# A change to a kernel

A Trainium2 kernel in raw Bass. Each change is traced through the code before it is run; then its result is given, and at the end why.

## The inputs

From the reference program:

~~~python
kernel_name = 'mk_vit_tower_d2_tok_img1024_r4_e45bf7'
~~~

The reference program's inputs, by name, type and shape:

~~~text
x: float32 [32, 3, 96, 96]
L0_tok_W_lin: float32 [256, 768]
L0_tok_b_lin: float32 [256]
L0_tok_class_token: float32 [1, 1, 256]
L0_tok_position_embeddings: float32 [1, 37, 256]
L0_attn_wq: float32 [16, 64, 256]
L0_attn_wk: float32 [16, 64, 256]
L0_attn_wv: float32 [16, 64, 256]
L0_attn_wo: float32 [256, 1024]
L0_ffn_w1: float32 [256, 1024]
L0_ffn_b1: float32 [1024]
L0_ffn_w2: float32 [1024, 256]
L0_ffn_b2: float32 [256]
L1_attn_Wq: float32 [256, 1024]
L1_attn_Wk: float32 [256, 1024]
L1_attn_Wv: float32 [256, 1024]
L1_attn_Wo: float32 [1024, 256]
L1_attn_bo: float32 [256]
L1_ffn_gate_weight: float32 [8, 256]
L1_ffn_w1: float32 [8, 1024, 256]
L1_ffn_b1: float32 [8, 1024]
L1_ffn_w2: float32 [8, 256, 1024]
L1_ffn_b2: float32 [8, 256]
~~~

## The kernel

This version passes the check below. Parts that the changes do not touch are left out, as marked.

~~~python
from contextlib import ExitStack
import concourse.bass as bass
from concourse import mybir
F32 = mybir.dt.float32
F32R = mybir.dt.float32r
BF16 = mybir.dt.bfloat16
I32 = mybir.dt.int32
ALU = mybir.AluOpType
ACT = mybir.ActivationFunctionType
AX_X = mybir.AxisListType.X
P = 128
B, C, IMG, PATCH = 32, 3, 96, 16
SIDE = IMG // PATCH
TOK = SIDE * SIDE + 1
D = 256
KD = D // P
KF = C * PATCH * PATCH // P
HEADS, DH = 16, 64
HD = HEADS * DH
KO = HD // P
FF = 1024
KH = FF // P
E = 8
TOPK = 4 * 256 * 6
NLOG = B * TOK * E
GI = 3
GW = GI * TOK + 1
MASK_ROWS = TOK + GI
# ... lines 29 to 48 stand in the diff
LAST = [max(u for u in range(NUNIT) if UNITS[u][0] == c) for c in range(NC)]
# ... lines 50 to 52 left out
LN_WHOLE = ((0, 0), (1, NC - 1), (2, 0), (3, NC - 1))
# ... lines 54 to 61 left out
BL = 32
# ... lines 63 to 70 left out
S_B2M = S_B1M + E * KH
# ... lines 72 to 80 stand in the diff
            return ctx.enter_context(nc.sbuf_tensor(name, shape, dt))
        def sem(name):
            return ctx.enter_context(nc.semaphore(name))
        h = sb("h", [P, KD, T])
# ... lines 85 to 93 stand in the diff
        probsT = sb("probsT", [P, 2, QH * GW])
        xc = sb("xc", [P, KD, CW])
        sq = sb("sq", [P, KD, CW])
        rs = sb("rs", [P, CW])
# ... lines 98 to 104 stand in the diff
        pick = sb("pick", [P, E], F32R)
        ident = sb("ident", [P, P])
# ... lines 107 to 118 left out
        kth = sb("kth", [P, 1])
        found = sb("found", [P, 1], I32)
# ... lines 121 to 128 stand in the diff
        BS = [bank["S0"], bank["S1"]]
        BT = [bank["T0"], bank["T1"]]
        BO = [bank["O0"], bank["O1"]]
        BH = BD + BS
        BF = BS + BD
        BJ = BD + [BO[1]]
# ... lines 135 to 142 stand in the diff
        w_in = sem("w_in")
# ... lines 144 to 154 left out
        b1_ready = sem("b1_ready")
        emb_mm = sem("emb_mm")
        h_set = sem("h_set")
        ln_mean = [sem(f"ln_mean{n}") for n in range(4)]
        ln_xc = [sem(f"ln_xc{n}") for n in range(4)]
        ln_sum = [sem(f"ln_sum{n}") for n in range(4)]
# ... lines 161 to 165 left out
        ln_out = [sem(f"ln_out{n}") for n in range(4)]
        qk_mm = [sem(f"qk_mm{n}") for n in range(2)]
        qk_act = [sem(f"qk_act{n}") for n in range(2)]
        v_mm = [sem(f"v_mm{n}") for n in range(2)]
# ... lines 170 to 180 left out
        out_mm = [sem(f"out_mm{n}") for n in range(2)]
        h_attn = [sem(f"h_attn{n}") for n in range(2)]
        ff1_mm = sem("ff1_mm")
        ff_t = sem("ff_t")
# ... lines 185 to 195 left out
        ff2_ev = sem("ff2_ev")
        h_ff = sem("h_ff")
        lt_mm = sem("lt_mm")
        lt_out = sem("lt_out")
# ... lines 200 to 208 left out
        m1_mm = sem("m1_mm")
# ... lines 210 to 212 left out
        m2_mm = sem("m2_mm")
# ... lines 214 to 220 stand in the diff
        W2_FF = FIRST_W + 5
# ... lines 222 to 227 left out
        def piece_split(i):
            if i >= LATE_W:
                return (dve_split, i - LATE_W + 1 - past(i))
# ... lines 231 to 246 stand in the diff
            if i == V_ATTN0:
                return w2f[:, :]
            return raw[:, ring(i) % 2, 0:piece_size(i)]
        def landed(eng, i):
            if i == V_ATTN0:
                eng.wait_ge(v0_in, 16)
            elif 2 <= i <= 4:
                eng.wait_ge(patch_in[i - 2], 16)
# ... lines 255 to 257 left out
        def w_half(t, k):
# ... lines 259 to 279 stand in the diff
            return wslot[:, slot(j), k, :].rearrange("p (a n) -> p a n", n=width)
# ... lines 281 to 284 left out
        def cols(g):
            return slice(g * GW, g * GW + NTOK[g])
        def packed(g):
# ... lines 288 to 315 stand in the diff
            c, dc = j // KD, j % KD
            a, w = MCHUNKS[c]
            pool.wait_ge(gb_act, PLACE[0, c] + 1)
            pool.wait_ge(m_y, j + 1)
            y = moe_y0(j)[:, 0:w]
# ... lines 321 to 346 stand in the diff
            return sum((n, k) not in LN_WHOLE for k in range(c + 1))
# ... lines 348 to 352 left out
        def place_in_half(u):
            c, half, g = UNITS[u]
            return GROUPS[c].index(g), len(GROUPS[c])
        def qk_blocks(u):
            if u >= NUNIT:
                return []
            c, half, g = UNITS[u]
# ... lines 360 to 373 left out
        def ln_due(l, u):
            if not 0 <= u < NUNIT:
                return None
            c, half, g = UNITS[u]
# ... lines 378 to 392 left out
        def out_bank(l, i):
            return BT[0] if (l, i) == (0, KD * NC - 1) else job_bank("out", i)
        def job_bank_free(l, kind, i):
# ... lines 396 to 403 stand in the diff
            half, k = i // 8 % 2, i % 8
            return KO * (k // QH) + QH * half + k % QH
        block = ctx.enter_context(nc.Block())
        @block.sync
        def _(sp):
            for i in range(NPIECE):
                if i == V_ATTN0:
                    sp.dma_start(w2f[:, :], weights[i - FIRST_W]).then_inc(v0_in, 16)
# ... lines 412 to 417 stand in the diff
                    sp.wait_ge(*piece_split(RING[ring(i) - 2]))
# ... lines 419 to 431 stand in the diff
                    dst, src = w_half(dst, 1), w_half(src, 1)
# ... lines 433 to 437 left out
                sp.dma_start(dst, src).then_inc(patch_in[i - 2] if 2 <= i <= 4 else raw_in[ring(i) % 2], 16)
                if i == 1:
                    sp.dma_start(prm[:, :], small).then_inc(small_in, 16)
# ... lines 441 to 452 stand in the diff
            nc.gpsimd.memset(c_eps[:, :], EPS).then_inc(consts, 1)
# ... lines 454 to 464 left out
            def normalise(l):
                for q in range(2 * NUNIT):
                    nt, k = NTOK[UNITS[q // 2][2]], QH * (q % 4)
# ... lines 468 to 472 left out
                split(i)
# ... lines 474 to 482 stand in the diff
        def split_products(pe, psum, w, xs, n, last_sem, between=None, first=True):
# ... lines 484 to 490 left out
                    between()
# ... lines 492 to 507 stand in the diff
                if last:
                    mm.then_inc(emb_mm, 1)
            def embed(c, dc):
                if dc == 0:
                    pe.wait_ge(*piece_split(1 + c))
                pe.wait_ge(h_set, KD * (c - 1) + dc + 1)
                embed_part(c, dc, range(KF), True, True)
            NORMED = [h_set, h_attn[0], h_ff, h_attn[1]]
# ... lines 516 to 522 stand in the diff
                if not whole:
                    pe.matmul(BLN[:, 0:w], mean_w[:, :], sq[:, 0, 0:w], start=True,
                              stop=True).then_inc(ln_mean[n], 1)
                    return
                for k in range(KD):
                    mm = pe.matmul(BLN[:, 0:w], mean_w[:, :], h[:, k, a:a + w],
                                   start=(k == 0), stop=(k == KD - 1))
                mm.then_inc(ln_mean[n], 1)
            def variance(n, c):
                a, w = span(n, c)
                whole = (n, c) in LN_WHOLE
                pe.wait_ge(*((ln_sq[n], c + 1) if whole else (ln_sum2[n], halves(n, c))))
                if not whole:
                    pe.matmul(BLN[:, 0:w], mean_w[:, :], sq[:, 0, 0:w], start=True,
                              stop=True).then_inc(ln_var[n], 1)
                    return
                for k in range(KD):
# ... lines 540 to 546 stand in the diff
                    pe.wait_ge(params, 6)
                pe.wait_ge(ln_out[3], c + 1)
                split_products(pe, ROUTER_BANK[c][0:GROWS, 0:w],
                               lambda i: [gateR[:, k, i, :] for k in range(2)],
                               lambda i: normed(i, slice(a, a + w)), KD, lt_mm)
            def turn_logits(c):
                pe.wait_ge(lt_out, max(c, 1) + 1)
                for g in TURNED[c]:
                    mm = pe.transpose(BT[0][0:NTOK[g], g * E:(g + 1) * E], logT[0:E, packed(g)], ident[0:E, 0:E])
# ... lines 556 to 564 stand in the diff
                    pe.wait_ge(s_exp[0], 2 * QH * NUNIT)
# ... lines 566 to 569 left out
                elif s >= 4:
                    pe.wait_ge(ff_t, s - 3)
                pe.matmul(BF[s % 4][:, 0:w], b1r[:, m * P:(m + 1) * P], one_r[:, 0:1].to_broadcast([P, w]), start=True, stop=False)
                split_products(pe, BF[s % 4][:, 0:w],
# ... lines 574 to 580 stand in the diff
                    pe.wait_ge(h_attn[0], KD * NC)
                else:
                    pe.wait_ge(ff2_ev, KD * (c - 1) + dc + 1)
                w2 = w2f[:, :].rearrange("p (a n) -> p a n", n=D)
                for i in range(KH):
                    mm = pe.matmul(BO[dc][:, 0:w], w2[:, i, dc * P:(dc + 1) * P],
                                   work[:, KH * (c % 2) + i, 0:w], start=(i == 0), stop=(i == KH - 1))
                mm.then_inc(ff2_mm, 1)
            def attention(l, n):
# ... lines 590 to 597 left out
                def project_qk(i):
# ... lines 599 to 602 left out
                    if i % 16 == 0:
                        pe.wait_ge(ln_out[n], c + 1)
# ... lines 605 to 610 left out
                def project_v(u):
                    c, half, g = UNITS[u]
# ... lines 613 to 619 left out
                def scores(u):
# ... lines 621 to 627 stand in the diff
                        pe.wait_ge(s_max[l], 2 * QH * u)
# ... lines 629 to 636 left out
                def transposes(q):
                    nt = NTOK[UNITS[q // 2][2]]
# ... lines 639 to 660 left out
                def project_out(c, dc):
# ... lines 662 to 667 left out
                    else:
# ... lines 669 to 675 stand in the diff
                    blocks, due = qk_blocks(u), out_due(u)
# ... lines 677 to 714 left out
                    if due is not None:
# ... lines 716 to 723 stand in the diff
                        variance(*ln_due(l, u - 1))
# ... lines 725 to 733 left out
# ... lines 734 to 763 stand in the diff
                pe.matmul(BT[1][:, 0:1], mean_w[:, :], count[:, i % 2:i % 2 + 1], start=True,
                          stop=True).then_inc(cnt_mm, 1)
            def moe_up(e, c):
                a, w = MCHUNKS[c]
# ... lines 768 to 796 stand in the diff
# ... lines 797 to 799 left out
            def spread_gate(i):
# ... lines 801 to 807 left out
                pe.matmul(BT[i % 2][:, 0:w], pick[:, e:e + 1].to_broadcast([P, P]), gateT[:, a:a + w],
# ... lines 809 to 815 stand in the diff
                for dc in range(KD):
                    if j >= 1:
                        pe.wait_ge(m_y, KD * (j - 1) + dc + 1)
# ... lines 819 to 829 stand in the diff
                    moe_down(*steps[n - 1])
            moe_down(*steps[-1])
        @block.scalar
        def _(act):
# ... lines 834 to 851 left out
            def square(n, c):
                w = span(n, c)[1]
                act.wait_ge(ln_xc[n], c + 1)
                if before(n, c):
                    n0, c0 = before(n, c)
                    act.wait_ge(ln_var[n0], c0 + 1)
                nc.scalar.activation(sq[:, :, 0:w], xc[:, :, 0:w], ACT.Square).then_inc(ln_sq[n], 1)
            def inv_root(n, c):
                w = span(n, c)[1]
                act.wait_ge(ln_var[n], c + 1)
                if before(n, c):
                    n0, c0 = before(n, c)
                    act.wait_ge(ln_out[n0], c0 + 1)
                nc.scalar.activation(rt[:, 0:w], BLN[:, 0:w], ACT.Ln,
                                     bias=c_eps[:, 0:1]).then_inc(ln_ln[n], 1)
                act.wait_ge(ln_ln[n], c + 1)
                nc.scalar.activation(rs[:, 0:w], rt[:, 0:w], ACT.Exp, scale=-0.5).then_inc(ln_rs[n], 1)
# ... lines 869 to 920 left out
# ... lines 921 to 931 stand in the diff
# ... lines 932 to 938 left out
            for p in range(NP):
                ff_knots(p)
                if p + 1 < NP:
# ... lines 942 to 951 stand in the diff
                if p == 3 * KH // 2:
                    square(2, 0)
# ... lines 954 to 970 stand in the diff
                if e >= 1 and e + 1 < E and c in (1, 2) and m == 0:
                    high_part(FIRST_W + W_MOE + 2 * e + 1 + c)
                act.wait_ge(m1_mm, s + 1)
# ... lines 974 to 978 left out
                if s // KH >= 2:
                    act.wait_ge(m2_mm, KD * (s // KH - 1))
# ... lines 981 to 985 left out
        def _(dve):
# ... lines 987 to 997 left out
            def low_quarter(i, k):
# ... lines 999 to 1001 left out
                nc.vector.tensor_tensor(low[:, sl], piece_raw(i)[:, sl], high.bitcast(F32)[:, sl],
# ... lines 1003 to 1011 stand in the diff
                        addT[:, dc:dc + 1, :].to_broadcast([P, ni, TOK]), ALU.add)
                ins.then_inc(h_set, 1)
            def center(n, c):
                a, w = span(n, c)
                dve.wait_ge(ln_mean[n], c + 1)
                if before(n, c):
                    n0, c0 = before(n, c)
                    dve.wait_ge(ln_out[n0], c0 + 1)
                mean = BLN[:, 0:w].rearrange("p (a n) -> p a n", a=1).to_broadcast([P, KD, w])
                nc.vector.tensor_tensor(xc[:, :, 0:w], h[:, :, a:a + w], mean,
# ... lines 1022 to 1028 stand in the diff
                                        ALU.add).then_inc(ln_sum[n], 1)
# ... lines 1030 to 1041 left out
            def apply(n, c, root):
# ... lines 1043 to 1048 left out
                nc.vector.tensor_tensor(xn[:, 1, :, a:a + w], x2, xn[:, 0, :, a:a + w].bitcast(F32),
                                        ALU.subtract).then_inc(ln_out[n], 1)
            def finish(n, c):
                apply(n, c, newton(n, c))
# ... lines 1053 to 1077 left out
            low_part(2)
# ... lines 1079 to 1105 stand in the diff
                low = b1r[BL:BL + 1, :]
                nc.vector.tensor_tensor(low, b1row[BL:BL + 1, :], low.bitcast(F32), ALU.subtract).then_inc(b1_ready, 1)
# ... lines 1108 to 1116 stand in the diff
                for row in (0, DH):
# ... lines 1118 to 1124 left out
            def attention(l):
                def move_v(u):
                    c, half, g = UNITS[u]
                    dve.wait_ge(v_mm[l], u + 1)
# ... lines 1129 to 1131 left out
                def row_max(q):
# ... lines 1133 to 1139 stand in the diff
                        k = QH * (q % 4) + i
                        nc.vector.tensor_tensor_reduce(
                            probs[0:nt, q % 4, i * GW:i * GW + nt], BS[q % 2][0:nt, i * GW:i * GW + nt],
                            maska[0:nt, l, 0:nt], -1.0, BIG, ALU.add, ALU.min,
                            negmax[0:nt, k:k + 1]).then_inc(s_max[l], 1)
                def invert_sums(q):
                    nt, k = NTOK[UNITS[q // 2][2]], QH * (q % 4)
                    dve.wait_ge(s_exp[l], QH * (q + 1))
                    nc.vector.reciprocal(rsum[0:nt, k:k + QH], sums[0:nt, k:k + QH]).then_inc(s_inv[l], 1)
                def move_t(q):
                    nt = NTOK[UNITS[q // 2][2]]
# ... lines 1151 to 1275 left out
            def ff_round(p):
# ... lines 1277 to 1279 left out
                if c >= 2:
# ... lines 1281 to 1289 stand in the diff
                nc.vector.scalar_tensor_tensor(h[:, dc, a:a + w], t, MAGIC_Y, h[:, dc, a:a + w], ALU.subtract,
                                               ALU.add).then_inc(h_ff, 1)
                dve.wait_ge(h_ff, KD * c + dc + 1)
            add_out = attention(0)
            for p in range(1, NP + 2):
# ... lines 1295 to 1308 left out
                    low_quarter(FIRST_W + 6, 3)
# ... lines 1310 to 1318 stand in the diff
                    ff_out1(p // 4 - 2, 1)
# ... lines 1320 to 1335 stand in the diff
            dve.wait_ge(dve_line, last)
# ... lines 1337 to 1373 left out
            def gate_high():
                dve.wait_ge(gt_gate, 1)
                nc.vector.tensor_copy(gateT[0:GROWS, 0:TC], logT).then_inc(gt_high, 1)
            def gate_low():
                dve.wait_ge(gt_high, 1)
# ... lines 1379 to 1385 stand in the diff
                                        ALU.subtract).then_inc(m_hid, 1)
            def moe_out(e, c):
                for dc in range(KD):
# ... lines 1389 to 1395 stand in the diff
                                            prm[:, S_B2M + dc * E:S_B2M + dc * E + 1], None,
# ... lines 1397 to 1414 stand in the diff
                    if c == 2 and m < SPLITS:
                        low_quarter(FIRST_W + W_MOE + 2 * e + 3, m)
                if m % 2 == 0 and 1 <= n <= 4 and s > KH:
# ... lines 1418 to 1424 stand in the diff
                    search(0)
# ... lines 1426 to 1435 left out
                if n == 5 and m == 3:
# ... lines 1437 to 1443 stand in the diff
def layout(i):
# ... lines 1445 to 1490 left out
~~~

## The check

Each version is built for the chip and then run in the instruction-level simulator with its race detector on. The run must end, and the outputs must be finite and agree with the reference within bounds. A version can fail by a data race, a semaphore race, a deadlock, NaN or inf, wrong values, a read of memory that it has not written, or a refusal by the build. The simulator fills memory that was never written with NaN and refuses most reads of bytes that still belong to an earlier tile.

## Change 1, to the kernel above

~~~diff
--- before.py
+++ after.py
@@ -29,20 +29,32 @@
 NG = -(-B // GI)
 NTOK = [min(GI, B - g * GI) * TOK for g in range(NG)]
 T = (NG - 1) * GW + NTOK[-1]
-GC = 3
+GC = 4
 CW = GC * GW
 NC = -(-NG // GC)
 CHUNKS = [(c * CW, min(CW, T - c * CW)) for c in range(NC)]
+EG = 3
+EW = EG * GW
+EC = -(-NG // EG)
+ECHUNKS = [(c * EW, min(EW, T - c * EW)) for c in range(EC)]
+EGROUPS = [list(range(c * EG, min((c + 1) * EG, NG))) for c in range(EC)]
+FC = 4
+FCUT = [0, 298, 596, 896, T]
+FCHUNKS = [(FCUT[c], FCUT[c + 1] - FCUT[c]) for c in range(FC)]
+FW = max(w for a, w in FCHUNKS)
+MC = 4
 GROWS = DH + E
 TC = B * TOK
-MW = 2 * -(-TC // (2 * NC))
-MCHUNKS = [(c * MW, min(MW, TC - c * MW)) for c in range(NC)]
+MW = 2 * -(-TC // (2 * MC))
+MCHUNKS = [(c * MW, min(MW, TC - c * MW)) for c in range(MC)]
 TM = GI * TOK
 GROUPS = [list(range(c * GC, min((c + 1) * GC, NG))) for c in range(NC)]
 PACKED = [(GROUPS[c][0] * TM, sum(NTOK[g] for g in GROUPS[c])) for c in range(NC)]
 RCUT = [a // 2 * 2 for a, w in PACKED] + [TC]
 RCHUNKS = [(RCUT[c], RCUT[c + 1] - RCUT[c]) for c in range(NC)]
 TURNED = [[g for g in range(NG) if RCUT[c] < g * TM + NTOK[g] <= RCUT[c + 1]] for c in range(NC)]
+def covering(cuts, end):
+    return next(i for i, (a, w) in enumerate(cuts) if a + w >= end) + 1
 QH = 4
 UNITS = [(c, half, g) for c in range(NC) for half in range(2) for g in GROUPS[c]]
 NUNIT = len(UNITS)
@@ -72,9 +84,11 @@
 S_GATE = S_B2M + KD * E
 S_END = S_GATE + KD * E
 SPLITS = 4
-NP = KH * NC // 2
+NP = KH * FC // 2
 PIECE = KD * 1024
 WSLOTS = 4
+HALVES = 3
+WW = FW + FW // 2
 def vit_tower(nc, x, w_lin, weights, small, ident_in, mask_in, b1_in, out):
     with ExitStack() as ctx:
         def sb(name, shape, dt=F32):
@@ -85,9 +99,8 @@
         xn = sb("xn", [P, 2, KD, T], F32R)
         wslot = sb("wslot", [P, WSLOTS, 2, PIECE], F32R)
         raw = sb("raw", [P, 2, PIECE])
-        hid = sb("hid", [P, 2, 2, KH * CW], F32R)
-        work = sb("work", [P, HEADS, CW])
-        ffs = sb("ffs", [P, 6, CW])
+        hid = sb("hid", [P, HALVES * 2 * QH * CW], F32R)
+        work = sb("work", [P, HEADS, WW])
         w2f = sb("w2f", [P, PIECE])
         vbuf = sb("vbuf", [P, 2, HD])
         probs = sb("probs", [P, 4, QH * GW])
@@ -98,7 +111,7 @@
         rt = sb("rt", [P, CW])
         prm = sb("prm", [P, S_END])
         addT = sb("addT", [P, KD, TOK])
-        gateT = sb("gateT", [P, NG * GW], F32R)
+        gateT = sb("gateT", [P, TC], F32R)
         b1r = gateT[:, 0:FF]
         gateR = gateT[:, 0:2 * KD * GROWS].rearrange("p (a k e) -> p a k e", a=2, k=KD)
         one_r = sb("one_r", [P, 1], F32R)
@@ -121,8 +134,8 @@
         tryb = sb("tryb", [P, 1], I32)
         newb = sb("newb", [P, 1], I32)
         logits, keys, below = (probsT[:, 0, i * NG * E:(i + 1) * NG * E] for i in range(3))
-        logT = ffs[0:GROWS, :, :].rearrange("p s n -> p (s n)")[:, 0:TC]
-        b1row = ffs[0:BL + 1, :, :].rearrange("p s n -> p (s n)")[:, 0:FF]
+        logT = w2f[0:GROWS, 0:TC]
+        b1row = w2f[0:BL + 1, 0:FF]
         bank = {n: ctx.enter_context(nc.psum_tensor(n, [P, 512], F32))
                 for n in ("D0", "D1", "S0", "S1", "T0", "T1", "O0", "O1")}
         BD = [bank["D0"], bank["D1"]]
@@ -135,8 +148,9 @@
         BLN = BT[1]
         small_in = sem("small_in")
         mats_in = sem("mats_in")
+        b1_landed = sem("b1_landed")
         raw_in = [sem("raw_in0"), sem("raw_in1")]
-        patch_in = [sem(f"patch_in{n}") for n in range(NC - 1)]
+        patch_in = [sem(f"patch_in{n}") for n in range(EC - 1)]
         high_ready = sem("high_ready")
         x0_in = sem("x0_in")
         v0_in = sem("v0_in")
@@ -214,7 +228,7 @@
         m_y = sem("m_y")
         h_moe = sem("h_moe")
         stored = sem("stored")
-        FIRST_W = 1 + NC
+        FIRST_W = 1 + EC
         NSTART = FIRST_W + 2
         LATE_W = FIRST_W + 4
         NPIECE = FIRST_W + len(weights)
@@ -231,16 +245,18 @@
             return (start_split, i + 1) if i < NSTART else (pool_split, i - NSTART + 1)
         def slot(j):
             return (j if j < 6 else j + 3) % WSLOTS
+        def embed_in(slot, k):
+            return hid[:, (2 * slot + k) * KF * EW:(2 * slot + k + 1) * KF * EW]
         def piece_place(i):
             if i == 0:
                 return [wslot[:, WSLOTS - 1, k, 0:KF * D] for k in range(2)]
             if i < FIRST_W:
                 c = i - 1
-                return [hid[:, c % 2, k, 0:KF * CHUNKS[c][1]] for k in range(2)]
+                return [embed_in(c % 2, k)[:, 0:KF * ECHUNKS[c][1]] for k in range(2)]
             return [wslot[:, slot(i - FIRST_W), k, :] for k in range(2)]
         def piece_raw(i):
             if 2 <= i <= 3:
-                n = KF * CW
+                n = KF * EW
                 return work[:, :, :].rearrange("p m n -> p (m n)")[:, (i - 2) * n:(i - 2) * n + piece_size(i)]
             if i == 4:
                 return vbuf[:, :, :].rearrange("p s n -> p (s n)")[:, 0:piece_size(i)]
@@ -259,21 +275,21 @@
             n = KF * D // 2
             return t[:, k * n:(k + 1) * n]
         def x0_half(t, k):
-            n = KF * CHUNKS[0][1] // 2
+            n = KF * ECHUNKS[0][1] // 2
             return t[:, k * n:(k + 1) * n]
         def piece_size(i):
-            return KF * D if i == 0 else KF * CHUNKS[i - 1][1] if i < FIRST_W else PIECE
+            return KF * D if i == 0 else KF * ECHUNKS[i - 1][1] if i < FIRST_W else PIECE
         def place_free(i):
             if i < FIRST_W:
                 return (emb_mm, KD * (i - 2)) if i >= 3 else None
             j = i - FIRST_W
             if j < WSLOTS - 1:
                 return None
-            return [(emb_mm, KD * NC),
+            return [(emb_mm, KD * EC),
                     (qk_mm[0], 16 * NC - 4), None, (qk_mm[0], 16 * NC), (v_mm[0], NUNIT), (out_mm[0], KD * NC),
-                    (ff1_mm, KH * NC), (qk_mm[1], 16 * NC - 4), (qk_mm[1], 16 * NC), (v_mm[1], NUNIT),
+                    (ff1_mm, KH * FC), (qk_mm[1], 16 * NC - 4), (qk_mm[1], 16 * NC), (v_mm[1], NUNIT),
                     (out_mm[1], KD * NC),
-                    ][j - 3] if j < 14 else ((m1_mm, m2_mm)[j % 2], (KH, KD)[j % 2] * NC * ((j - 14) // 2 + 1))
+                    ][j - 3] if j < 14 else ((m1_mm, m2_mm)[j % 2], (KH, KD)[j % 2] * MC * ((j - 14) // 2 + 1))
         W_QKVO = [0, 6]
         W_FF, W_MOE = 4, 10
         def weight(j, k, width):
@@ -288,28 +304,31 @@
             return slice(g * TM, g * TM + NTOK[g])
         def span(n, c):
             return PACKED[c] if n == 3 else CHUNKS[c]
+        def normed_from(n, c):
+            end = sum(CHUNKS[c])
+            return (KD * covering(ECHUNKS, end), KD * (c + 1), KD * covering(FCHUNKS, end), KD * (c + 1))[n]
         def ff_bufs(p):
-            w = CHUNKS[2 * p // KH][1]
+            w = FCHUNKS[2 * p // KH][1]
             def pair(t, k):
-                return t[:, 2 * k * CW:2 * (k + 1) * CW].rearrange("p (i n) -> p i n", i=2)
+                return t[:, 2 * k * FW:2 * (k + 1) * FW].rearrange("p (i h n) -> p i h n", i=2, h=2)
             if p % 3 == 0:
-                three = [ffs[:, 2 * k:2 * k + 2, :] for k in range(3)]
+                three = [work[:, 4 * k:4 * k + 4, FW:WW].rearrange("p (i h) n -> p i h n", i=2) for k in range(3)]
             elif p % 3 == 1:
                 three = ([pair(probs[:, :, :].rearrange("p s n -> p (s n)"), k) for k in range(2)]
                          + [pair(probsT[:, :, :].rearrange("p s n -> p (s n)"), 0)])
             else:
                 flat = vbuf[:, :, :].rearrange("p s n -> p (s n)")
                 three = [pair(flat, k) for k in range(3)]
-            return [t[:, :, 0:w] for t in three]
+            return [t[:, :, :, 0:w // 2] for t in three]
         def ff_rows(p):
             c, m = 2 * p // KH, 2 * p % KH
-            return work[:, KH * (c % 2) + m:KH * (c % 2) + m + 2, 0:CHUNKS[c][1]]
+            return work[:, KH * (c % 2) + m:KH * (c % 2) + m + 2, 0:FCHUNKS[c][1]].rearrange("p i (h n) -> p i h n", h=2)
         def moe_add(pool, e, c, dc):
             a, w = MCHUNKS[c]
-            j = (e * NC + c) * KD + dc
+            j = (e * MC + c) * KD + dc
             pool.wait_ge(m_y, j + 1)
-            if j >= KD * NC:
-                pool.wait_ge(h_moe, j - KD * NC + 1)
+            if j >= KD * MC:
+                pool.wait_ge(h_moe, j - KD * MC + 1)
             nc.gpsimd.tensor_tensor(h[:, dc, a:a + w], h[:, dc, a:a + w], moe_y(j)[:, 0:w],
                                     ALU.add).then_inc(h_moe, 1)
         def moe_first(pool, j):
@@ -321,26 +340,29 @@
             nc.gpsimd.tensor_tensor(y, y, moe_gate(0, c)[:, 0:w], ALU.mult).then_inc(y0_gated, 1)
             pool.wait_ge(y0_gated, j + 1)
             nc.gpsimd.tensor_tensor(h[:, dc, a:a + w], h[:, dc, a:a + w], y, ALU.add).then_inc(h_moe, 1)
-        SPREAD = [(e, c) for e in [1, 0] + list(range(2, E)) for c in range(NC)]
+        SPREAD = [(e, c) for e in [1, 0] + list(range(2, E)) for c in range(MC)]
         PLACE = {ec: i for i, ec in enumerate(SPREAD)}
         def spread_at(e, c, m):
             if e == 1 and c == 2:
                 return m
             return PLACE[e, m // 2] if e >= 2 and c == 1 and m % 2 else None
         def moe_y0(j):
-            return vbuf[:, j // 3, j % 3 * CW:(j % 3 + 1) * CW] if j < 6 else probs[:, j - 6, 0:CW]
+            return vbuf[:, j // 3, j % 3 * MW:(j % 3 + 1) * MW] if j < 6 else probs[:, j - 6, 0:MW]
+        def moe_in(slot, k, m, w):
+            at = ((2 * slot + k) * KH + m) * MW
+            return hid[:, at:at + w]
         def moe_hid(s, k):
-            j, m, w = s // KH, s % KH, MCHUNKS[s // KH % NC][1]
-            return hid[:, j % 2, k, m * CW:m * CW + w]
+            j, m, w = s // KH, s % KH, MCHUNKS[s // KH % MC][1]
+            return moe_in(j % 2, k, m, w)
         def moe_g(s):
             return work[:, s % 4, :]
         def moe_y(j):
             return work[:, 4 + j % 4, :]
         def moe_gate(e, c):
-            return work[:, 8 + (e % 2) * NC + c, :]
+            return work[:, 8 + (e % 2) * MC + c, :]
         def heads_out(k, c, half, a, nt):
-            m = QH * half
-            return hid[:, c % 2, k, :].rearrange("p (m n) -> p m n", n=CW)[:, m:m + QH, a:a + nt]
+            at = (2 * ((2 * c + half) % HALVES) + k) * QH * CW
+            return hid[:, at:at + QH * CW].rearrange("p (m n) -> p m n", n=CW)[:, :, a:a + nt]
         def out_pair(nt):
             return BO[0][:, 0:QH * GW].rearrange("p (m n) -> p m n", n=GW)[:, :, 0:nt]
         def halves(n, c):
@@ -396,8 +418,8 @@
             j = JOB[kind, i] - 3
             if j < 0:
                 if l == 0:
-                    return (h_set, KD * (NC - 1) + j + 4) if j + 3 < KD else None
-                return (ff_t, KH * NC + j + 2) if j + 3 < KD else (ff2_ev, KD * NC)
+                    return (h_set, KD * (EC - 1) + j + 4) if j + 3 < KD else None
+                return (ff_t, KH * FC + j + 2) if j + 3 < KD else (ff2_ev, KD * FC)
             old, k = JOBS[j]
             return ({"qk": qk_act, "v": v_dve, "out": h_attn}[old][l], k + 1)
         def qk_row(i):
@@ -412,6 +434,9 @@
                     continue
                 if i == W2_FF:
                     sp.wait_ge(*piece_split(V_ATTN0))
+                    sp.dma_start(b1row[0:1, :], b1_in).then_inc(b1_landed, 16)
+                    sp.dma_start(b1row[BL:BL + 1, :], b1_in).then_inc(b1_landed, 16)
+                    sp.wait_ge(b1_ready, 3)
                     sp.dma_start(w2f[:, :], weights[i - FIRST_W]).then_inc(w2_in, 16)
                     continue
                 if i >= FIRST_W:
@@ -419,13 +444,13 @@
                 if i == 0:
                     src = w_lin
                 elif i < FIRST_W:
-                    a, w = CHUNKS[i - 1]
+                    a, w = ECHUNKS[i - 1]
                     src = x[:, :, a:a + w]
                 else:
                     src = weights[i - FIRST_W]
                 dst = piece_raw(i)
                 if i == 0:
-                    n, w0 = KF // 2, CHUNKS[0][1]
+                    n, w0 = KF // 2, ECHUNKS[0][1]
                     sp.dma_start(w_half(dst, 0), w_half(src, 0)).then_inc(w_in, 16)
                     sp.dma_start(x0_half(piece_raw(1), 0).rearrange("p (k n) -> p k n", k=n),
                                  x[:, 0:n, 0:w0]).then_inc(x0_in, 16)
@@ -441,12 +466,10 @@
                 if i == 2:
                     sp.dma_start(ident[:, :], ident_in).then_inc(mats_in, 16)
                     sp.dma_start(maska[:, :, :], mask_in).then_inc(mats_in, 16)
-                    sp.dma_start(b1row[0:1, :], b1_in).then_inc(mats_in, 16)
-                    sp.dma_start(b1row[BL:BL + 1, :], b1_in).then_inc(mats_in, 16)
             for c, (a, w) in enumerate(MCHUNKS):
-                sp.wait_ge(h_moe, KD * NC * (E - 1) + KD * (c + 1))
+                sp.wait_ge(h_moe, KD * MC * (E - 1) + KD * (c + 1))
                 sp.dma_start(out[:, :, a:a + w], h[:, :, a:a + w]).then_inc(stored, 16)
-            sp.wait_ge(stored, 16 * NC)
+            sp.wait_ge(stored, 16 * MC)
         @block.gpsimd
         def _(pool):
             nc.gpsimd.memset(mean_w[:, :], 1.0 / D).then_inc(consts, 1)
@@ -474,9 +497,9 @@
             normalise(0)
             normalise(1)
             for e in range(1, E):
-                for c in range(NC):
+                for c in range(MC):
                     if e == 1 and c == 0:
-                        for j in range(KD * NC):
+                        for j in range(KD * MC):
                             moe_first(pool, j)
                     for dc in range(KD):
                         moe_add(pool, e, c, dc)
@@ -492,16 +515,17 @@
             mm.then_inc(last_sem, 1)
         @block.tensor
         def _(pe):
-            def hidden(slot, kk, a, w):
-                return [hid[:, slot, k, kk * CW + a:kk * CW + a + w] for k in range(2)]
+            def heads(c, m):
+                at = [(2 * ((2 * c + m // QH) % HALVES) + k) * QH * CW + m % QH * CW for k in range(2)]
+                return [hid[:, i:i + CHUNKS[c][1]] for i in at]
             def normed(kk, sl):
                 return [xn[:, k, kk, sl] for k in range(2)]
             def embed_part(c, dc, ks, first, last):
-                a, w = CHUNKS[c]
+                a, w = ECHUNKS[c]
                 wl = [wslot[:, WSLOTS - 1, k, 0:KF * D].rearrange("p (a n) -> p a n", n=D) for k in range(2)]
                 for i in ks:
                     (wh, ww) = [t[:, i, dc * P:(dc + 1) * P] for t in wl]
-                    (xh, xl) = [hid[:, c % 2, k, i * w:(i + 1) * w] for k in range(2)]
+                    (xh, xl) = [embed_in(c % 2, k)[:, i * w:(i + 1) * w] for k in range(2)]
                     for a, b in ((wh, xh), (wh, xl), (ww, xh)):
                         mm = pe.matmul(BD[dc][:, 0:w], a, b, start=first, stop=(last and i == KF - 1 and a is ww))
                         first = False
@@ -516,7 +540,7 @@
             def mean(n, c):
                 a, w = span(n, c)
                 whole = (n, c) in LN_WHOLE
-                pe.wait_ge(*((NORMED[n], KD * (c + 1)) if whole else (ln_sum[n], halves(n, c))))
+                pe.wait_ge(*((NORMED[n], normed_from(n, c)) if whole else (ln_sum[n], halves(n, c))))
                 if before(n, c):
                     n0, c0 = before(n, c)
                     pe.wait_ge(ln_out[n0], c0 + 1)
@@ -540,7 +564,7 @@
                     mm = pe.matmul(BLN[:, 0:w], mean_w[:, :], sq[:, k, 0:w],
                                    start=(k == 0), stop=(k == KD - 1))
                 mm.then_inc(ln_var[n], 1)
-            ROUTER_BANK = [BO[0], BT[0], BS[1], BO[1]]
+            ROUTER_BANK = [BO[0], BT[0], BO[1]]
             def router(c):
                 a, w = RCHUNKS[c]
                 if c == 0:
@@ -556,9 +580,9 @@
                 mm.then_inc(log_mm, 1)
             def ff_up1(s):
                 c, m = s // KH, s % KH
-                a, w = CHUNKS[c]
+                a, w = FCHUNKS[c]
                 if m == 0:
-                    pe.wait_ge(ln_out[1], c + 1)
+                    pe.wait_ge(ln_out[1], covering(CHUNKS, a + w))
                 if s == 0:
                     wait_weight(pe, W_FF)
                     pe.wait_ge(b1_ready, 3)
@@ -574,7 +598,7 @@
                                lambda i: [weight(W_FF, k, FF)[:, i, m * P:(m + 1) * P] for k in range(2)],
                                lambda i: normed(i, slice(a, a + w)), KD, ff1_mm, first=False)
             def ff_down(c, dc):
-                a, w = CHUNKS[c]
+                a, w = FCHUNKS[c]
                 pe.wait_ge(ff_hid, KH * (c + 1))
                 if c == 0:
                     pe.wait_ge(w2_in, 16)
@@ -621,7 +645,7 @@
                     c, half, g = UNITS[u]
                     nt, a = NTOK[g], g * GW - CHUNKS[c][0]
                     if u == 0:
-                        pe.wait_ge(mats_in, 64)
+                        pe.wait_ge(mats_in, 32)
                     if place_in_half(u)[0] == 0:
                         pe.wait_ge(qk_act[l], 16 * c + 8 * (half + 1))
                     if u >= 1:
@@ -669,7 +693,7 @@
                         take_bank("out", KD * c + dc)
                     split_products(pe, out_bank(l, KD * c + dc)[:, 0:w],
                                    lambda i: [weight(o_w, k, D)[:, i, dc * P:(dc + 1) * P] for k in range(2)],
-                                   lambda i: hidden(c % 2, i, 0, w), KO, out_mm[l])
+                                   lambda i: heads(c, i), KO, out_mm[l])
                 for i in range(8):
                     project_qk(i)
                 for u in range(NUNIT + 2):
@@ -716,8 +740,7 @@
                         project_out(due, 1)
                     if l == 1 and u == NUNIT + 1:
                         router(1)
-                        mean(3, 3)
-                        router(2)
+                        mean(3, NC - 1)
                     for i in blocks[blocks_first(u):]:
                         project_qk(i)
                     if ln_due(l, u - 1):
@@ -734,30 +757,32 @@
             for dc in range(KD):
                 embed_part(0, dc, range(KF // 2, KF), False, True)
             embed(1, 0)
-            mean(0, 0)
             embed(1, 1)
-            variance(0, 0)
-            for c in (2, 3):
+            for c in range(2, EC):
+                if c == 2:
+                    mean(0, 0)
                 for dc in range(KD):
                     embed(c, dc)
+                    if (c, dc) == (2, 1):
+                        variance(0, 0)
             attention(0, 0)
-            for s in range(6, NC * KH):
+            for s in range(6, FC * KH):
                 c, m = s // KH, s % KH
                 ff_up1(s)
                 if (c, m) == (1, 1):
-                    mean(1, 3)
+                    mean(1, NC - 1)
                 if (c, m) == (1, 4):
-                    variance(1, 3)
-                if c >= 1 and m == (5 if c == NC - 1 else 6):
+                    variance(1, NC - 1)
+                if c >= 1 and m == (5 if c == FC - 1 else 6):
                     ff_down(c - 1, 0)
                 if c >= 2 and m == 1:
                     ff_down(c - 2, 1)
-                if (c, m) == (NC - 1, 3):
+                if (c, m) == (FC - 1, 3):
                     mean(2, 0)
             variance(2, 0)
-            ff_down(NC - 2, 1)
+            ff_down(FC - 2, 1)
             for dc in range(KD):
-                ff_down(NC - 1, dc)
+                ff_down(FC - 1, dc)
             attention(1, 2)
             def sum_counts(i):
                 pe.wait_ge(cnt_ready, i + 1)
@@ -768,29 +793,27 @@
                 if c == 0:
                     wait_weight(pe, W_MOE + 2 * e)
                 if e == 0:
-                    pe.wait_ge(ln_out[3], c + 1)
+                    pe.wait_ge(ln_out[3], covering(PACKED, a + w))
                 for m in range(KH):
-                    s = (e * NC + c) * KH + m
+                    s = (e * MC + c) * KH + m
                     if s >= 4:
                         pe.wait_ge(m_high, s - 3)
                     elif s == 0:
                         pe.wait_ge(h_attn[1], KD * NC)
-                    elif s == 3:
-                        pe.wait_ge(lt_out, 3)
                     split_products(pe, BH[s % 4][:, 0:w],
                                    lambda i: [weight(W_MOE + 2 * e, k, FF)[:, i, m * P:(m + 1) * P] for k in range(2)],
                                    lambda i: normed(i, slice(a, a + w)), KD, m1_mm)
                     if s == 0:
-                        variance(3, 3)
-                    if s in (2, 3, 4):
+                        variance(3, NC - 1)
+                    if s in (2, 3):
                         turn_logits(s - 2)
                     if s == 5:
-                        router(3)
+                        router(2)
                     if s == 6:
-                        turn_logits(3)
+                        turn_logits(2)
                     if spread_at(e, c, m) is not None:
                         spread_gate(spread_at(e, c, m))
-                    n = e * NC + c
+                    n = e * MC + c
                     if m % 2 and 1 <= n <= 5:
                         i = 8 * (n - 1) + m // 2 - 1
                         if n == 1 and m <= 3:
@@ -809,7 +832,7 @@
                           start=True, stop=True).then_inc(gb_mm, 1)
             def moe_down(e, c):
                 a, w = MCHUNKS[c]
-                j = e * NC + c
+                j = e * MC + c
                 pe.wait_ge(m_hid, KH * (j + 1))
                 if c == 0:
                     wait_weight(pe, W_MOE + 2 * e + 1)
@@ -819,11 +842,11 @@
                     split_products(pe, BO[dc][:, 0:w],
                                    lambda i: [weight(W_MOE + 2 * e + 1, k, D)[:, i, dc * P:(dc + 1) * P]
                                               for k in range(2)],
-                                   lambda i: hidden(j % 2, i, 0, w), KH, m2_mm,
+                                   lambda i: [moe_in(j % 2, k, i, w) for k in range(2)], KH, m2_mm,
                                    between=(lambda: sum_counts(8 * j + 3 + 2 * dc)) if e == 0 else None)
                     if e == 0:
                         sum_counts(8 * j + 4 + 2 * dc)
-            steps = [(e, c) for e in range(E) for c in range(NC)]
+            steps = [(e, c) for e in range(E) for c in range(MC)]
             for n, (e, c) in enumerate(steps):
                 moe_up(e, c)
                 if n >= 1:
@@ -921,11 +944,11 @@
             high_part(FIRST_W + 1)
             high_part(FIRST_W + 2)
             def ff_load(s):
-                v = ff_bufs(s // 2)[0][:, s % 2, :]
+                v = ff_bufs(s // 2)[0][:, s % 2, :, :]
                 act.wait_ge(ff1_mm, s + 1)
                 if s // 2 >= 3:
                     act.wait_ge(ff_q, s // 2 - 2)
-                nc.scalar.activation(v, BF[s % 4][:, 0:CHUNKS[s // KH][1]], ACT.Identity,
+                nc.scalar.activation(v, BF[s % 4][:, 0:FCHUNKS[s // KH][1]].rearrange("p (h n) -> p h n", h=2), ACT.Identity,
                                      bias=c_magic[:, 0:1], scale=UNIT).then_inc(ff_t, 1)
             def ff_knots(p):
                 v, y1, y0 = ff_bufs(p)
@@ -942,10 +965,10 @@
                     ff_load(2 * p + 2)
                     ff_load(2 * p + 3)
                 if p == 3:
-                    square(1, 3)
+                    square(1, NC - 1)
                 if p == 7:
                     nc.scalar.preload_act_table_set("natural_log_exp_and_others")
-                    inv_root(1, 3)
+                    inv_root(1, NC - 1)
                     nc.scalar.preload_act_table_set("gelu_and_others")
                 if p in (KH, 3 * KH // 2):
                     high_part(FIRST_W + 5 + p // 4)
@@ -954,17 +977,17 @@
             nc.scalar.preload_act_table_set("natural_log_exp_and_others")
             inv_root(2, 0)
             attention(1)
-            square(3, 3)
-            inv_root(3, 3)
+            square(3, NC - 1)
+            inv_root(3, NC - 1)
             def spread(i):
                 e, c = SPREAD[i]
                 w = MCHUNKS[c][1]
                 act.wait_ge(gb_mm, i + 1)
                 if e >= 2:
-                    act.wait_ge(m_y, KD * ((e - 2) * NC + c + 1))
+                    act.wait_ge(m_y, KD * ((e - 2) * MC + c + 1))
                 nc.scalar.activation(moe_gate(e, c)[:, 0:w], BT[i % 2][:, 0:w], ACT.Copy).then_inc(gb_act, 1)
-            for s in range(E * NC * KH):
-                e, c, m = s // (NC * KH), s // KH % NC, s % KH
+            for s in range(E * MC * KH):
+                e, c, m = s // (MC * KH), s // KH % MC, s % KH
                 w = MCHUNKS[c][1]
                 if s in (2 * KH, 3 * KH):
                     high_part(FIRST_W + W_MOE + s // KH)
@@ -1003,9 +1026,9 @@
                                         ALU.subtract).then_inc(dve_split if k == SPLITS - 1 else dve_part, 1)
             def set_h(c, dc):
                 dve.wait_ge(emb_mm, KD * c + dc + 1)
-                for g in GROUPS[c]:
+                for g in EGROUPS[c]:
                     ni = NTOK[g] // TOK
-                    a = g * GW - CHUNKS[c][0]
+                    a = g * GW - ECHUNKS[c][0]
                     ins = nc.vector.tensor_tensor(
                         h[:, dc, cols(g)].rearrange("p (i n) -> p i n", n=TOK),
                         BD[dc][:, a:a + NTOK[g]].rearrange("p (i n) -> p i n", n=TOK),
@@ -1022,7 +1045,7 @@
                                         ALU.subtract).then_inc(ln_xc[n], 1)
             def add_halves(n, c):
                 a, w = span(n, c)
-                dve.wait_ge((h_set, h_attn[0], h_ff, h_attn[1])[n], KD * (c + 1))
+                dve.wait_ge((h_set, h_attn[0], h_ff, h_attn[1])[n], normed_from(n, c))
                 n0, c0 = before(n, c)
                 dve.wait_ge(ln_var[n0], c0 + 1)
                 nc.vector.tensor_tensor(sq[:, 0, 0:w], h[:, 0, a:a + w], h[:, 1, a:a + w],
@@ -1079,27 +1102,28 @@
             set_h(0, 1)
             low_part(3)
             set_h(1, 0)
+            set_h(1, 1)
             center(0, 0)
-            set_h(1, 1)
             low_part(4)
+            set_h(2, 0)
+            set_h(2, 1)
             root = newton(0, 0)
-            set_h(2, 0)
             apply(0, 0, root)
-            set_h(2, 1)
             low_part(FIRST_W)
             set_h(3, 0)
             set_h(3, 1)
             low_part(FIRST_W + 1)
             def clear_gaps():
-                dve.wait_ge(emb_mm, KD * NC)
+                dve.wait_ge(emb_mm, KD * EC)
                 nc.vector.memset(
-                    hid[:, :, :, :].rearrange("p s k (m n) -> p (s k m) n", n=GW)[:, :, GW - 1:GW].bitcast(F32), 0.0)
+                    hid[:, :].rearrange("p (m n) -> p m n", n=GW)[:, :, GW - 1:GW].bitcast(F32), 0.0)
             def prepare():
                 dve.wait_ge(gt_pick, 1)
                 for row in (0, DH):
                     ins = nc.vector.tensor_copy(pick[row:row + E, :], ident[row:row + E, row:row + E])
                 ins.then_inc(gt_pick, 1)
                 dve.wait_ge(consts, 7)
+                dve.wait_ge(b1_landed, 32)
                 for row in (0, BL):
                     nc.vector.tensor_copy(b1r[row:row + 1, :], b1row[row:row + 1, :]).then_inc(b1_ready, 1)
                 dve.wait_ge(b1_ready, 2)
@@ -1108,9 +1132,9 @@
             def move_logits(c):
                 a, w = RCHUNKS[c]
                 dve.wait_ge(lt_mm, c + 1)
-                nc.vector.tensor_copy(logT[:, a:a + w], (BO[0], BT[0], BS[1], BO[1])[c][0:GROWS, 0:w]).then_inc(lt_out, 1)
+                nc.vector.tensor_copy(logT[:, a:a + w], (BO[0], BT[0], BO[1])[c][0:GROWS, 0:w]).then_inc(lt_out, 1)
             def prepare_gates():
-                dve.wait_ge(ff1_mm, KH * NC)
+                dve.wait_ge(ff1_mm, KH * FC)
                 nc.vector.memset(gateT[:, :].bitcast(F32), 0.0).then_inc(params, 1)
                 dve.wait_ge(params, 4)
                 gate_w = prm[:, S_GATE:S_END].rearrange("p (k e) -> p k e", k=KD)
@@ -1133,7 +1157,7 @@
                     nt = NTOK[UNITS[q // 2][2]]
                     dve.wait_ge(s_mm[l], q // 2 + 1)
                     if q == 0:
-                        dve.wait_ge(mats_in, 64)
+                        dve.wait_ge(mats_in, 32)
                     if q >= 4:
                         dve.wait_ge(t_mm[l], q - 3)
                     for i in range(QH):
@@ -1281,9 +1305,9 @@
                     dve.wait_ge(ff2_mm, KD * (c - 1))
                 nc.vector.tensor_scalar(ff_rows(p), y0, MAGIC_Y, MAGIC_Y, ALU.add, ALU.subtract).then_inc(ff_hid, 2)
             def ff_out1(c, dc):
-                a, w = CHUNKS[c]
+                a, w = FCHUNKS[c]
                 dve.wait_ge(ff2_mm, KD * c + dc + 1)
-                t = probs[:, :, :].rearrange("p s n -> p (s n)")[:, 4 * CW:4 * CW + w]
+                t = probs[:, :, :].rearrange("p s n -> p (s n)")[:, 4 * FW:4 * FW + w]
                 nc.vector.tensor_scalar(t, BO[dc][:, 0:w], prm[:, S_B2F + dc:S_B2F + dc + 1], MAGIC_Y, ALU.add,
                                         ALU.add).then_inc(ff2_ev, 1)
                 dve.wait_ge(ff2_ev, KD * c + dc + 1)
@@ -1310,9 +1334,9 @@
                 if p in (1, 2):
                     add_out(NC - 1, p - 1)
                 if p == 3:
-                    center(1, 3)
+                    center(1, NC - 1)
                 if p == 9:
-                    finish(1, 3)
+                    finish(1, NC - 1)
                 if p in (7, 11, 15):
                     ff_out1(p // 4 - 1, 0)
                 if p in (10, 14):
@@ -1320,16 +1344,15 @@
                 if p == 3 * KH // 2:
                     center(2, 0)
             root = newton(2, 0)
-            ff_out1(NC - 2, 1)
+            ff_out1(FC - 2, 1)
             apply(2, 0, root)
             for dc in range(KD):
-                ff_out1(NC - 1, dc)
+                ff_out1(FC - 1, dc)
             for k in range(SPLITS):
                 low_quarter(FIRST_W + 7, k)
             attention(1)
             move_logits(1)
-            center(3, 3)
-            move_logits(2)
+            center(3, NC - 1)
             dve.wait_ge(o_mm[1], NUNIT)
             for t, value in ((logits, BIG), (keys, BIG)):
                 last = tick(nc.vector.memset(t, value))
@@ -1379,7 +1402,7 @@
                 low = gateT[DH:GROWS, 0:TC]
                 nc.vector.tensor_tensor(low, logT[DH:GROWS, :], low.bitcast(F32), ALU.subtract).then_inc(gt_ready, 1)
             def moe_low(s):
-                w = MCHUNKS[s // KH % NC][1]
+                w = MCHUNKS[s // KH % MC][1]
                 dve.wait_ge(m_gelu, s + 1)
                 dve.wait_ge(m_high, s + 1)
                 nc.vector.tensor_tensor(moe_hid(s, 1), moe_g(s)[:, 0:w], moe_hid(s, 0).bitcast(F32),
@@ -1389,7 +1412,7 @@
                     moe_out1(e, c, dc)
             def moe_out1(e, c, dc):
                 w = MCHUNKS[c][1]
-                j = (e * NC + c) * KD + dc
+                j = (e * MC + c) * KD + dc
                 dve.wait_ge(m2_mm, j + 1)
                 if e == 0:
                     nc.vector.tensor_scalar(moe_y0(j)[:, 0:w], BO[dc][:, 0:w],
@@ -1397,18 +1420,18 @@
                                             ALU.add).then_inc(m_y, 1)
                     return
                 dve.wait_ge(gb_act, PLACE[e, c] + 1)
-                if j >= KD * NC + 4:
+                if j >= KD * MC + 4:
                     dve.wait_ge(h_moe, j - 3)
                 nc.vector.scalar_tensor_tensor(
                     moe_y(j)[:, 0:w], BO[dc][:, 0:w], prm[:, S_B2M + dc * E + e:S_B2M + dc * E + e + 1],
                     moe_gate(e, c)[:, 0:w], ALU.add, ALU.mult).then_inc(m_y, 1)
-            finish(3, 3)
+            finish(3, NC - 1)
             for k in (SPLITS - 2, SPLITS - 1):
                 low_quarter(FIRST_W + W_MOE + 1, k)
-            steps = [(e, c) for e in range(E) for c in range(NC)]
-            for s in range(E * NC * KH):
+            steps = [(e, c) for e in range(E) for c in range(MC)]
+            for s in range(E * MC * KH):
                 n, m = s // KH, s % KH
-                if n >= NC and n + NC < E * NC:
+                if n >= MC and n + MC < E * MC:
                     e, c = steps[n]
                     if c == 1 and m >= KH - SPLITS:
                         low_quarter(FIRST_W + W_MOE + 2 * e + 2, m - (KH - SPLITS))
@@ -1418,7 +1441,7 @@
                     search(8 * (n - 1) + m // 2)
                 moe_low(s)
                 if s == 2:
-                    move_logits(3)
+                    move_logits(2)
                 if s == 5:
                     start_search()
                 if s == 6:
@@ -1437,7 +1460,7 @@
                     gate_high()
                 if n == 5 and m == 5:
                     gate_low()
-                if m == 1 and n >= NC + 2:
+                if m == 1 and n >= MC + 2:
                     moe_out(*steps[s // KH - 2])
             moe_out(*steps[-2])
             moe_out(*steps[-1])
~~~

### Trace

1. Hunks in order.
   - Constants: GC=4. New EG/EW/EC/ECHUNKS/EGROUPS, FC/FCUT/FCHUNKS/FW and MC; MCHUNKS now counts by MC.
   - NP, HALVES and WW are set; hid is flat, work is wider, ffs is dropped, gateT is TC wide.
   - logT and b1row move into w2f; new semaphore b1_landed; patch_in and FIRST_W use EC.
   - embed_in, piece_place, piece_raw, x0_half, piece_size and place_free follow the embedding chunks.
   - normed_from is new; ff_bufs and ff_rows use (i h n) views; the MoE helpers use MC and MW; heads_out uses three half-slots; job_bank_free is changed.
   - Sync: the b1 loads move behind V_ATTN0 and the stores use MC. GpSimd: MC loops.
   - TensorE: heads, embed_part, mean, ROUTER_BANK, ff_up1, ff_down, the top-level order, moe_up, moe_down.
   - ScalarE: ff_load view, NC-1 indices, spread, MoE loop.
   - VectorE: set_h, add_halves, start order, clear_gaps, prepare, move_logits, ff_out1, the feed-forward loop, MoE.

2. Numbers. TOK=37, GW=112, NG=11, T=1194. CHUNKS are (0,448), (448,448), (896,298), so NC=3. ECHUNKS have widths 336, 336, 336, 186, so EC=4. FCHUNKS end at 298, 596, 896, 1194, with FW=300. TC=1184, MW=296, MC=4. KH=8, KD=2, KF=6, NP=16. The widest chunk is 448 fp32, within the 512 of one PSUM bank.

3. Does hid still hold its users? It has 3\*2\*4\*448=10752 elements, equal to the old 2\*2\*8\*336. embed_in ends at 4\*6\*336=8064, moe_in at 4\*8\*296=9472, and heads_out at 6\*1792=10752. clear_gaps splits 10752 into 96 rows of 112. All fit.

4. Space. Removing ffs returns 8064 bytes and gateT returns 192. work grows by 16\*114\*4=7296; xc and sq grow by 896 each; rs and rt by 448 each. Net growth is 1728 bytes per partition. Lines 107 to 118 are left out, so the total cannot be formed. The printed large tensors (h 9552, xn 19104, wslot 65536, raw 16384, hid 43008, work 28800, w2f 8192, vbuf 8192, probs 7168, probsT 3584, xc and sq 7168, rs and rt 3584, gateT 4736) make 225008 bytes, below the 229376 active bytes, with small tensors still to add. Nothing printed shows an overflow.

5. Feed-forward views. `pair` takes 600 elements: vbuf needs 1800 of 2048, probs 1200 of 1792, probsT 600 of 896. The temporary in ff_out1 takes probs 1200 to 1500. The third set uses `work[:, 4 * k:4 * k + 4, FW:WW]`, columns 300 to 450 of rows 0 to 11, while ff_rows stays in columns 0 to 300. All widths are even, so h=2 divides them. The last attention chunk is only 298 wide, so it stays below column 300 too. No overlap.

6. Is heads_out reusing a half-slot too early? (c,half)=(1,1) takes slot 0, which chunk 0 half 0 used. The writer's waits and out_due lie in lines left out, so this cannot be decided here. In unit order, half 1 of chunk 1 begins at unit 12, four units after chunk 0 ends at unit 7.

7. b1row in w2f. Sync waits on the V_ATTN0 split, loads both rows with +16 each on b1_landed, then waits `b1_ready, 3` before W2_FF overwrites w2f. VectorE waits `b1_landed, 32` and then makes three b1_ready increments. The call site of prepare is left out. mats_in now has two loads, 32 in total, and both waiters say 32.

8. Embedding. TensorE places mean(0,0) after embed(1,1). `normed_from(0,0)` is KD\*covering(ECHUNKS,448)=4, met by set_h(0,\*) and set_h(1,\*), which VectorE issues before center(0,0). embed(2,0) needs h_set 3 and embed(2,1) needs 4, both also before center. variance(0,0) follows embed(2,1); VectorE's set_h(2,0) and set_h(2,1) precede `newton(0, 0)`, so embed(3,\*) and newton do not block each other. This start has no cycle.

9. Layer norm 2, chunk 0, is the same kind of place. LN_WHOLE holds (2,0), so mean(2,0) waits `NORMED[n], normed_from(n, c)`, that is h_ff. The chunk ends at 448. FCHUNKS end at 298 and then 596, so covering gives 2 and the wait is h_ff >= 4.

10. Who raises h_ff? Only ff_out1, by 1 per call, on VectorE. In the VectorE loop `for p in range(1, NP + 2)`:
   - p=7: `ff_out1(p // 4 - 1, 0)` is ff_out1(0,0), h_ff 1.
   - p=10: `ff_out1(p // 4 - 2, 1)` is ff_out1(0,1), h_ff 2.
   - p=11: ff_out1(1,0), h_ff 3.
   - p=14: ff_out1(1,1), h_ff 4.
   - p=15: ff_out1(2,0), h_ff 5.
   
   The calls' own wait `h_ff, KD * c + dc + 1` agrees: 1, 2, 3, 4, 5.

11. Where does VectorE first need mean(2,0)? In the same loop, `if p == 3 * KH // 2:` then `center(2, 0)`. 3\*8//2 is 12. center begins with `dve.wait_ge(ln_mean[n], c + 1)`, that is ln_mean[2] >= 1. The first increment of that semaphore comes from mean(2,0), in TensorE's stream after the h_ff >= 4 wait.

12. Could h_ff be 4 by p=12? VectorE's stream is in order, and at p=12 only the calls at 7, 10 and 11 have been issued, giving 3. The fourth stands at p=14, behind the wait. So VectorE at p=12 waits for TensorE's mean(2,0); TensorE at (c,m)=(3,3) waits for h_ff 4; and that comes only from VectorE's p=14. The cycle does not depend on timing.

13. Test against the old count: before the change, mean(2,0) waited `KD * (c + 1)` = 2, reached at p=10, ahead of p=12, so no cycle was present. The change widened chunk 0 to 448 and cut the feed-forward at 298, raising the need to 4, while the p=12 test stayed.

14. Does ScalarE offer a way out? `if p == 3 * KH // 2: square(2, 0)` waits ln_xc[2], which center raises, so ScalarE stalls as well. The Trainium skill's debugging page names an unsatisfiable set of semaphore waits as a usual cause of a hang, which is this shape.

15. Remaining places, briefly. The router uses three banks, BO[0], BT[0] and BO[1], and move_logits lists the same three. SPREAD and moe_gate use rows 8 to 15 with MC=4. moe_y0 ends at 888 of 1024 in vbuf, and at 296 of 448 in probs. The MoE waits use covering(PACKED, ...), giving 1, 2, 2, 3. No failure is seen there, and all of it runs after the stall.

16. Weighing. The cycle of steps 9 to 12 lies wholly in printed lines and holds on every schedule. The half-slot reuse of step 6 is only possible, and undecided. The forecast is that the run stops in the first layer's feed-forward, with VectorE held in center(2,0), TensorE in mean(2,0) and ScalarE in square(2,0).

Verdict before the run: it deadlocks (chance of passing: 3 in 100).

### Result

The version deadlocked.

~~~text
DeadlockException: Deadlock detected!
simulate(): machine quiescent with 17 timeline(s) still parked — deadlock:
  core 0 I-11172: parked on SemWait { wait: SyncWait { sync_type: semaphore, id: 128, ant_name: Some("ln_mean2"), wait_mode: sem_ge_imm, wait_value: Some(1), wait_reg: None }, receive_overhead_ns: 11 }
  core 0 I-228: parked on SemWait { wait: SyncWait { sync_type: semaphore, id: 177, ant_name: Some("s_inv1"), wait_mode: sem_ge_imm, wait_value: Some(1), wait_reg: None }, receive_overhead_ns: 35 }
  core 0 I-2391: parked on SemWait { wait: SyncWait { sync_type: semaphore, id: 208, ant_name: Some("h_ff"), wait_mode: sem_ge_imm, wait_value: Some(4), wait_reg: None }, receive_overhead_ns: 12 }
[cut]
~~~

## Trying a fix

Steps 9 to 14 found it: VectorE's `center(2, 0)` at p=12 waits for `ln_mean2` 1, TensorE's `mean(2, 0)` for `h_ff` 4, raised at p=14. The second parked line, `s_inv1` 1, waits for layer two. The centring and its `square(2, 0)` must follow `ff_out1(1, 1)`.

~~~diff
--- before.py
+++ after.py
@@ -973,5 +973,5 @@
                 if p in (KH, 3 * KH // 2):
                     high_part(FIRST_W + 5 + p // 4)
-                if p == 3 * KH // 2:
+                if p == 14:
                     square(2, 0)
             nc.scalar.preload_act_table_set("natural_log_exp_and_others")
@@ -1342,5 +1342,5 @@
                 if p in (10, 14):
                     ff_out1(p // 4 - 2, 1)
-                if p == 3 * KH // 2:
+                if p == 14:
                     center(2, 0)
             root = newton(2, 0)
~~~

At p=14 the fourth `h_ff` increment precedes `center(2, 0)`. VectorE likely works on pair 13 there, whose two products precede `mean(2, 0)` on TensorE. ScalarE issues its p=14 work before `square(2, 0)`, and `variance(2, 0)` stays after the loop, so no new cycle is seen. No space is added. Layer two and the experts were hidden by the stall and remain the main risk. Chance of passing: 66 in 100.

The patched version deadlocked.

~~~text
DeadlockException: Deadlock detected!
simulate(): machine quiescent with 17 timeline(s) still parked — deadlock:
  core 0 I-11192: parked on SemWait { wait: SyncWait { sync_type: semaphore, id: 195, ant_name: Some("ff_t"), wait_mode: sem_ge_imm, wait_value: Some(30), wait_reg: None }, receive_overhead_ns: 11 }
  core 0 I-228: parked on SemWait { wait: SyncWait { sync_type: semaphore, id: 177, ant_name: Some("s_inv1"), wait_mode: sem_ge_imm, wait_value: Some(1), wait_reg: None }, receive_overhead_ns: 35 }
  core 0 I-230: parked on DeviceAcquire { device: Engine { engine: Pool, component: WAIT_STAGE }, role: OTHER, parts: DeviceParts { mask: 65535, mode: 0 } }
  core 0 I-232: parked on DeviceAcquire { device: Engine { engine: Pool, component: WAIT_STAGE }, role: OTHER, parts: DeviceParts { mask: 65535, mode: 0 } }
[cut]
~~~

### A second try, on top of the first

The run shows that the first cause was right and the patch fell short: VectorE now waits for `ff_t` 30, and the `ln_mean2` wait no longer shows. `ff_t` rises once per `ff_load`, so 30 needs `ff_load(29)`, whose `ff1_mm` 30 needs `ff_up1(29)`, at (c, m) = (3, 5). TensorE issues `mean(2, 0)` after s=27, (3, 3), and waits there for `h_ff` 4. VectorE likely wants pair p, not p-1, at the head of iteration p, so at p=14 it needs s=29 before it can issue `ff_out1(1, 1)`, the fourth increment. TensorE's own line is likely in the cut part. `mean(2, 0)` must therefore follow `ff_up1(29)`, while `center(2, 0)` and `square(2, 0)` stay at p=14. Moving only these later would leave the wait on `h_ff` ahead of s=29.

~~~diff
--- before.py
+++ after.py
@@ -778,5 +778,5 @@
                 if c >= 2 and m == 1:
                     ff_down(c - 2, 1)
-                if (c, m) == (FC - 1, 3):
+                if (c, m) == (FC - 1, 5):
                     mean(2, 0)
             variance(2, 0)
~~~

After `ff_up1(29)`, ScalarE's p=13 loads can bring `ff_t` to 30, VectorE reaches `ff_out1(1, 1)`, and `mean(2, 0)` finds `h_ff` 4. `ff_down(2, 0)` now stands in front; it needs `ff_hid` 24, likely given by VectorE's p=13, and `ff2_ev` 3 from p=11. `ff_up1(30)` follows `mean(2, 0)` and serves only later pairs. No space changes. Layer two and the experts remain unrun, which holds the chance down. Chance of passing: 68 in 100.

The patched version passed the check.

The run confirms that moving the mean, centring and square together lets the version pass; the patched version was not run on a chip. This is a cure that keeps all of the change; the mean, the centring and the square only stand later in their streams.  "Must therefore follow" is too strong: `ff_out1(1, 1)` could likely move to p=13 instead. No hunk was tested alone.

## Why change 1 failed

The rule: an in-order engine must not wait for a result that needs an increment it issues later itself. It comes from the order of the streams in the code. Before the change one feed-forward chunk covered layer norm chunk 0, so the mean needed 2 increments, both issued by p=10.

The runs bear out a second cycle on the same count, which the first hid. The fourth call stands at p=14, and the work at the head of that iteration, in left-out lines, likely needs pair 14. TensorE had its wait before s=29, the second half of that pair. The rule there: a wait must stand behind every product that the producer needs before it can issue the counted increment. In the kernel before the change the call at p=10 likely needed no product as late as s=27, where the mean stood; the lines that would settle it are left out.

The Trainium skill's page on debugging hangs lists an unsatisfiable set of semaphore waits as a usual cause, so a chip would likely hang too, though none was run.

The trace in hindsight. The trace's forecast was right by the right cause; steps 9 to 12 decided it. It did not ask which products VectorE needs before its p=14 call, and the first try's run showed that second cycle.

Step 4's total of 225008 bytes was held only against 229376, while the Trainium skill gives about 208 KiB usable on SBUF, 212992 bytes, which the total exceeds. So "Nothing printed shows an overflow" was not earned from the numbers; only the build's acceptance shows that the allocation passes here. Step 6's half-slot reuse and step 7's placement of `prepare` rested on left-out lines; the patched version keeps both and passes the simulator. Step 14's ScalarE stall is not in the printed part of the message.

To carry over. When the cut of a stage changes, recompute each semaphore count that one stage takes from another stage's cut. Then check that every increment it needs stands in the producer's in-order stream ahead of any wait on a result that the consumer makes only after that count, and that the consumer has issued all that the producer needs to get there before it waits.
